# A change to a kernel

A Trainium2 kernel in Tile for eight cores. Each change is traced through the code before it is run; then its result is given, and at the end why.

## The inputs

From the reference program:

~~~python
kernel_name = 'mk_adaln_d1_jaxref_r8_0d9c51'
~~~

The reference program's inputs, by name, type and shape, before any split over the cores:

~~~text
L0_attn_x: bfloat16 [2, 1024, 256]
L0_attn_Wq: bfloat16 [256, 256]
L0_attn_bq: bfloat16 [256]
L0_attn_Wk: bfloat16 [256, 256]
L0_attn_bk: bfloat16 [256]
L0_attn_Wv: bfloat16 [256, 256]
L0_attn_bv: bfloat16 [256]
L0_attn_Wo: bfloat16 [256, 256]
L0_attn_bo: bfloat16 [256]
L0_ffn_gate_w: bfloat16 [32, 256]
L0_ffn_w1: bfloat16 [32, 256, 176]
L0_ffn_w2: bfloat16 [32, 176, 256]
L0_ffn_w3: bfloat16 [32, 256, 176]
L0_ffn_sw1: bfloat16 [256, 352]
L0_ffn_sw2: bfloat16 [352, 256]
L0_ffn_sw3: bfloat16 [256, 352]
L0_c: bfloat16 [2, 256]
L0_wmod: bfloat16 [256, 1536]
~~~

## The kernel

This version passes the check below. Lines that stand in the diff are not repeated here, as marked.

~~~python
import numpy as np
import concourse.bass as bass
import concourse.tile as tile
from concourse import mybir
import ml_dtypes
BF = mybir.dt.bfloat16
F32 = mybir.dt.float32
ACTF = mybir.ActivationFunctionType
ALU = mybir.AluOpType
AX = mybir.AxisListType
GROUPS = [list(range(8))]
NE = 32
NI = 176
CAP = 256.0
TINY = float(np.finfo(np.float32).tiny)
def input_shard_spec():
    ax = ("core_a", "core_b", "hbm")
    return {
        "L0_attn_Wq": (None, ax),
        "L0_attn_Wk": (None, ax),
        "L0_attn_Wv": (None, ax),
        "L0_attn_bq": (ax,),
        "L0_attn_bk": (ax,),
    }
def _tables():
    bf = ml_dtypes.bfloat16
    ratio = np.float32(2.0 ** (-8.0 / 16))
    slopes = (ratio ** np.arange(1, 17, dtype=np.float32)).astype(np.float32)
    dist = np.arange(1 - 1024, 1, dtype=np.float32)
    auxr = np.zeros((8, 7, 1024), np.float32)
    for g in range(8):
        auxr[g, 0] = 1.0
        for h in range(2):
            v = (np.float32(4.0) * slopes[2 * g + h] * dist).astype(np.float32)
            hi = v.astype(bf).astype(np.float32)
            r = v - hi
            mid = r.astype(bf).astype(np.float32)
            lo = r - mid
            auxr[g, 1 + 3 * h] = hi
            auxr[g, 2 + 3 * h] = mid
            auxr[g, 3 + 3 * h] = lo
    auxl = np.zeros((7, 128), np.float32)
    for h in range(2):
        q0, k0 = 32 * h, 64 + 32 * h
        auxl[0, q0 + 16:q0 + 19] = 1.0
        auxl[0, k0 + 19:k0 + 22] = 1.0
        auxl[1 + 3 * h, q0 + 19] = -1.0
        for i in range(3):
            auxl[1 + 3 * h + i, k0 + 16 + i] = 1.0
    cw = np.zeros((8, 2, 16), np.float32)
    for p in range(8):
        cw[p, 0, 0:8] = np.arange(8) < p
        cw[p, 1, 0:8] = 1.0
        cw[p, 1, 8:16] = np.arange(8) < p
    ident = np.eye(128, dtype=np.float32)
    neg = -30000.0
    mkk = np.tril(np.full((128, 128), neg, np.float32), -1)
    tri = np.triu(np.ones((128, 128), np.float32), 1)
    ones = np.ones((128, 128), np.float32)
    sel = np.zeros((128, 128), np.float32)
    for h in range(2):
        sel[32 * h:32 * h + 16, h] = 1.0
        sel[64 + 32 * h:64 + 32 * h + 16, 2 + h] = 1.0
    mats = np.stack([ident, mkk, ones, tri, sel, mkk.T], axis=1)
    cw = np.ascontiguousarray(np.broadcast_to(cw[:, None], (8, 128, 2, 16)))
    return auxr.astype(bf), auxl.astype(bf), cw, mats.astype(bf)
def kernel(tc, ins, outs):
    nc = tc.nc
    x = ins["L0_attn_x"]
    out = outs[0]
    auxr_np, auxl_np, cw_np, mats_np = _tables()
    auxr_d = nc.inline_tensor(auxr_np, name="auxrtab")
    auxl_d = nc.inline_tensor(auxl_np, name="auxltab")
    cw_d = nc.inline_tensor(cw_np, name="cwtab")
    negi_d = nc.inline_tensor(np.ascontiguousarray(np.broadcast_to(-np.arange(1, 33, dtype=np.float32), (128, 32))), name="negitab")
    mats_d = nc.inline_tensor(mats_np, name="matstab")
    from contextlib import ExitStack
    with ExitStack() as st:
        sb = st.enter_context(tc.sbuf_pool(name="sb", bufs=1))
# ... lines 80 to 88 stand in the diff
                inc = cc.remote_dma_broadcast_einops(dst, src, remote_sem=r, **kw)
                cc.wait_inc(r, inc, acquire=[dst])
        pid = nc.sync.partition_id()
        xo = sb.tile([128, 2, 256], BF, name="xo")
        nc.sync.dma_start(out=xo[:], in_=x[:, bass.ds(pid * 128, 128), :].rearrange("b p d -> p b d"))
        c2 = sb.tile([2, 256], BF, name="c2")
        nc.scalar.dma_start(out=c2[:], in_=ins["L0_c"][:, :])
        mats = sb.tile([128, 6, 128], BF, name="mats")
        nc.scalar.dma_start(out=mats[:], in_=mats_d[:, :, :])
        ident, mkk, ones, tri, sel, mkq = [mats[:, i, :] for i in range(6)]
        wmod = sb.tile([128, 2, 1536], BF, name="wmod")
        wmsrc = ins["L0_wmod"].rearrange("(j p) m -> p j m", p=128)
        nc.scalar.dma_start(out=wmod[:, :, 0:512], in_=wmsrc[:, :, 0:512])
        auxr = sb.tile([7, 1024], BF, name="auxr")
        nc.sync.dma_start(out=auxr[:], in_=auxr_d[bass.ds(pid, 1), :, :].rearrange("g p t -> p (g t)"))
        auxl = sb.tile([7, 128], BF, name="auxl")
        nc.scalar.dma_start(out=auxl[:], in_=auxl_d[:, :])
        brow = sb.tile([1, 2, 32], BF, name="brow")
        wqkv = sb.tile([128, 3, 2, 32], BF, name="wqkv")
        for i, n in enumerate(["Wq", "Wk", "Wv"]):
# ... lines 109 to 115 stand in the diff
        nc.sync.dma_start(out=bvc[:], in_=ins["L0_attn_bv"].rearrange("(j p) -> p j", p=128))
        bor = sb.tile([1, 256], BF, name="bor")
        nc.sync.dma_start(out=bor[:], in_=ins["L0_attn_bo"].rearrange("(o m) -> o m", o=1))
        gw = sb.tile([32, 256], BF, name="gw")
        nc.sync.dma_start(out=gw[:], in_=ins["L0_ffn_gate_w"][:, :])
        cwt = sb.tile([128, 2, 16], F32, name="cwt")
        nc.sync.dma_start(out=cwt[:], in_=cw_d[bass.ds(pid, 1), :, :, :].rearrange("g p a k -> p (g a) k"))
        negi = sb.tile([128, 32], F32, name="negi")
        nc.sync.dma_start(out=negi[:], in_=negi_d[:, :])
        w13 = sb.tile([128, 2, 32, 352], BF, name="w13")
        w2s = sb.tile([128, 47, 256], BF, name="w2s")
        sw13 = sb.tile([128, 2, 2, 352], BF, name="sw13")
        w2flat = ins["L0_ffn_w2"].rearrange("e i d -> (e i) d")
        def load_w13(e0):
            return [nc.sync.dma_start(
                out=w13[:, wi, e0:e0 + 8, :],
                in_=ins["L0_ffn_" + n][e0:e0 + 8].rearrange("e (p j) i -> p e (j i)", j=2))
                for wi, n in enumerate(["w1", "w3"])]
        def load_w2(c0):
            return [nc.sync.dma_start(out=w2s[:, c0:c0 + 11, :],
                                      in_=w2flat[c0 * 128:(c0 + 11) * 128, :].rearrange("(c p) d -> p c d", p=128))]
        for wi, n in enumerate(["sw1", "sw3"]):
            nc.sync.dma_start(out=sw13[:, wi], in_=ins["L0_ffn_" + n].rearrange("(p j) i -> p j i", j=2))
        nc.sync.dma_start(out=w2s[:, 44:46, :], in_=ins["L0_ffn_sw2"][0:256, :].rearrange("(c p) d -> p c d", p=128))
        nc.sync.dma_start(out=w2s[0:96, 46, :], in_=ins["L0_ffn_sw2"][256:352, :])
        mrk = sb.tile([1, 4], BF, name="mrk")
        def gated(slot, src, loads):
            m = nc.gpsimd.tensor_copy(out=mrk[:, slot:slot + 1], in_=src)
# ... lines 144 to 166 stand in the diff
        scT = sb.tile([128, 2, 2], BF, name="scT")
        nc.vector.tensor_copy(out=scT[:], in_=ptp[:, 0:8].rearrange("p (j k) -> p j k", j=2)[:, :, 0:2])
        pm1 = sm("pm1")
# ... lines 170 to 207 stand in the diff
                in_=wqkv[:, i].rearrange("p j (h r) -> p j h r", h=2))
# ... lines 209 to 295 stand in the diff
                        nc.tensor.matmul(sp[:, c0:c0 + w], lhsT=qT[b][:, qi * 128:(qi + 1) * 128], rhs=kT[b][:, h, c0:c0 + w], start=True, stop=True)
                    nc.vector.tensor_tensor(out=sp[:, n - 128:n], in0=sp[:, n - 128:n], in1=mkq, op=ALU.add)
                    mf = wk.tile([128, 1], F32, name="mf")
                    nc.vector.tensor_reduce(out=mf[:], in_=sp[:, 0:n], axis=AX.X, op=ALU.max)
                    c = 32 * h + 20
# ... lines 301 to 331 stand in the diff
                    nc.tensor.transpose(pcxv[:, t, 32 * h:32 * h + 17], cx[hs, t * 128:(t + 1) * 128], ident[hs, hs])
            for h in range(2):
                rlf = wk.tile([128, 8], F32, name="rl")
                nc.vector.reciprocal(out=rlf[:], in_=pcxv[:, :, 32 * h + 16])
# ... lines 336 to 418 stand in the diff
            mk = sb.tile([128, 32], BF, name="mk%d" % b)
            m8 = sb.tile([128, 8], F32, name="m8%d" % b)
# ... lines 421 to 458 stand in the diff
                    for j in range(2):
                        if gi == 16:
                            rhs = sw13[:, wi, j, :]
                        else:
                            rhs = w13[:, wi, 2 * gi:2 * gi + 2, j * NI:(j + 1) * NI]
# ... lines 464 to 469 stand in the diff
                    for k in range(2):
                        e = 2 * gi + k
                        nc.vector.scalar_tensor_tensor(out=hw[:, e * NI:(e + 1) * NI], in0=hh[:, 512 + k * NI:512 + (k + 1) * NI],
                                                       scalar=wg[b][:, e:e + 1], in1=s[:, k * NI:(k + 1) * NI], op0=ALU.mult, op1=ALU.mult)
            def tr(chunks):
                ptm = sm("ptm", BF)
# ... lines 476 to 527 stand in the diff
~~~

## The check

Each version is built for the chip and then run in the instruction-level simulator with its race detector on. The run must end, and the outputs must be finite and agree with the reference within bounds. A version can fail by a data race, a semaphore race, a deadlock, NaN or inf, wrong values, a read of memory that it has not written, or a refusal by the build. The simulator fills memory that was never written with NaN and refuses most reads of bytes that still belong to an earlier tile. Tile gives a tile its slot at its first write; tiles of one tag take their slots in the order in which the code first writes them, while other ready work may be reordered; a deadlock over slots is found when the kernel is built.

## Change 1, to the kernel above

~~~diff
--- before.py
+++ after.py
@@ -80,9 +80,9 @@
         wk = st.enter_context(tc.sbuf_pool(name="wk", bufs=2))
         ps = st.enter_context(tc.psum_pool(name="ps", bufs=1))
         def big(name):
-            return ps.tile([128, 1024], F32, name=name, tag="big", bufs=2)
+            return ps.tile([128, 1024], F32, name=name, tag="big", bufs=3)
         def sm(name, dt=F32):
-            return ps.tile([128, 512 if dt == F32 else 1024], dt, name=name, tag="sm", bufs=4)
+            return ps.tile([128, 512 if dt == F32 else 1024], dt, name=name, tag="sm", bufs=2)
         def coll(dst, src, **kw):
             with tc.collective(replica_groups=GROUPS, shared_outs=[dst], sems=1) as cc:
                 (r,) = cc.sems
@@ -109,7 +109,8 @@
             nc.sync.dma_start(out=wqkv[:, i], in_=ins["L0_attn_" + n].rearrange("(j p) m -> p j m", p=128))
         for i, n in enumerate(["bq", "bk"]):
             nc.sync.dma_start(out=brow[:, i, :], in_=ins["L0_attn_" + n].rearrange("(o m) -> o m", o=1))
-        nc.scalar.dma_start(out=wmod[:, :, 512:1536], in_=wmsrc[:, :, 512:1536])
+        def wload2():
+            nc.scalar.dma_start(out=wmod[:, :, 512:1536], in_=wmsrc[:, :, 512:1536])
         wo = sb.tile([128, 2, 256], BF, name="wo")
         nc.sync.dma_start(out=wo[:], in_=ins["L0_attn_Wo"].rearrange("(j p) m -> p j m", p=128))
         bvc = sb.tile([128, 2], BF, name="bvc")
@@ -144,23 +145,68 @@
             for fn, i in loads:
                 for d in fn(i):
                     tc.add_manual_dep(d.ins, m.ins.name, mybir.DependencyInfo(mybir.DependencyClass.Sync, mybir.DependencyReason.DATA), reason="weights behind the exchange")
+        done = {}
+        heap = []
+        def start(t, gen):
+            heap.append([t, len(heap), gen])
+        def run():
+            waiting = []
+            now = 0.0
+            while heap or waiting:
+                assert heap, [w[0] for w in waiting]
+                heap.sort(key=lambda e: (e[0], e[1]))
+                t, i, gen = heap.pop(0)
+                now = max(now, t)
+                try:
+                    r = next(gen)
+                except StopIteration:
+                    r = None
+                if isinstance(r, str):
+                    if r in done:
+                        heap.append([now, i, gen])
+                    else:
+                        waiting.append((r, i, gen))
+                elif r is not None:
+                    heap.append([now + r, i, gen])
+                for w in [w for w in waiting if w[0] in done]:
+                    waiting.remove(w)
+                    heap.append([now, w[1], w[2]])
+        def half(name, dt=F32):
+            t = big(name)
+            return t[:, 0:512] if dt == F32 else t[:].bitcast(dt)[:, 0:1024]
+        junk = sb.tile([1, 8], F32, name="junk")
+        nc.vector.memset(junk[:], 0.0)
+        nc.scalar.activation(junk[:], junk[:], ACTF.Tanh)
+        wqp = sb.tile([128, 2, 128], BF, name="wqp")
+        nc.vector.memset(wqp[:], 0.0)
         mhalf = sb.tile([128, 8], F32, name="mhalf")
         nc.vector.memset(mhalf[:], -0.5)
-        wqp = sb.tile([128, 2, 128], BF, name="wqp")
-        nc.vector.memset(wqp[:], 0.0)
+        euler = sb.tile([128, 32], F32, name="euler")
+        nc.vector.memset(euler[:], float(np.e))
         vau, kz = [], []
         for b in range(2):
-            z = sb.tile([128, 2, 1024], BF, name="kz%d" % b)
-            nc.gpsimd.memset(z[:], 0.0)
-            kz.append(z)
             v = sb.tile([128, 8, 2, 17], BF, name="vau%d" % b)
-            nc.gpsimd.memset(v[:], 1.0)
+            nc.vector.memset(v[:], 1.0)
             vau.append(v)
+            kz.append(sb.tile([128, 2, 1024], BF, name="kz%d" % b))
+        nc.gpsimd.memset(kz[0][:], 0.0)
+        wload2()
         th = sb.tile([2, 256], F32, name="th")
         nc.scalar.activation(th[:], c2[:], ACTF.Tanh, scale=0.5)
         sc = sb.tile([2, 256], BF, name="sc")
         nc.vector.scalar_tensor_tensor(out=th[:], in0=th[:], scalar=1.0, in1=c2[:], op0=ALU.add, op1=ALU.mult)
         nc.vector.tensor_scalar_mul(out=sc[:], in0=th[:], scalar1=0.5)
+        def rstd(dst, var):
+            nc.vector.tensor_scalar_add(out=dst, in0=var, scalar1=1e-5)
+            nc.gpsimd.tensor_tensor(out=dst, in0=dst, in1=mhalf[:, 0:dst.shape[1]], op=ALU.pow)
+        stt = sb.tile([128, 2, 6], F32, name="stt")
+        mv = sb.tile([128, 2, 2], F32, name="mv")
+        rs = sb.tile([128, 2], F32, name="rs")
+        for b in range(2):
+            nc.vector.bn_stats(out=stt[:, b, :], in_=xo[:, b, :])
+        for b in range(2):
+            nc.vector.bn_aggr(out=mv[:, b, :], in_=stt[:, b, :])
+        rstd(rs[:], mv[:, :, 1])
         ptp = sm("ptp", BF)
         for j in range(2):
             nc.tensor.transpose(ptp[:, 4 * j:4 * j + 2], sc[:, j * 128:(j + 1) * 128], ident[0:2, 0:2])
@@ -170,38 +216,33 @@
         for k in range(4):
             for j in range(2):
                 nc.tensor.matmul(pm1[:, 2 * k:2 * k + 2], lhsT=wmod[:, j, k * 128:(k + 1) * 128], rhs=scT[:, j, :], start=j == 0, stop=j == 1)
+        xn = sb.tile([128, 2, 256], BF, name="xn")
+        for b in range(2):
+            nc.vector.tensor_scalar(out=xn[:, b, :], in0=xo[:, b, :], scalar1=mv[:, b, 0:1], scalar2=rs[:, b:b + 1], op0=ALU.subtract, op1=ALU.mult)
         sac = sb.tile([128, 2, 2], F32, name="sac")
         cac = sb.tile([128, 2, 2], F32, name="cac")
         pm1v = pm1[:, 0:8].rearrange("p (k j r) -> p k j r", k=2, j=2)
         nc.vector.tensor_copy(out=sac[:], in_=pm1v[:, 0])
         nc.vector.tensor_scalar_add(out=cac[:], in0=pm1v[:, 1], scalar1=1.0)
-        def layernorm(src, dst, nt, tag):
-            stt = sb.tile([128, nt, 6], F32, name="stt" + tag)
-            mv = sb.tile([128, nt, 2], F32, name="mv" + tag)
-            rs = sb.tile([128, nt], F32, name="rs" + tag)
-            for t in range(nt):
-                nc.vector.bn_stats(out=stt[:, t, :], in_=src(t))
-                nc.vector.bn_aggr(out=mv[:, t, :], in_=stt[:, t, :])
-            nc.vector.tensor_scalar_add(out=rs[:], in0=mv[:, :, 1], scalar1=1e-5)
-            nc.gpsimd.tensor_tensor(out=rs[:], in0=rs[:], in1=mhalf[:, 0:nt], op=ALU.pow)
-            for t in range(nt):
-                nc.vector.tensor_scalar(out=dst(t), in0=src(t), scalar1=mv[:, t, 0:1], scalar2=rs[:, t:t + 1], op0=ALU.subtract, op1=ALU.mult)
         hTall = []
         for b in range(2):
-            xn = sb.tile([128, 256], BF, name="xn%d" % b)
-            layernorm(lambda t: xo[:, b, :], lambda t: xn[:], 1, "a%d" % b)
-            pt = sm("pt", BF)
+            pt = half("pt", BF)
             hTo = sb.tile([128, 2, 128], BF, name="hTo%d" % b)
             for j in range(2):
-                nc.tensor.transpose(pt[:, j * 128:(j + 1) * 128], xn[:, j * 128:(j + 1) * 128], ident)
-            nc.vector.tensor_scalar(out=hTo[:, 0, :], in0=pt[:, 0:128], scalar1=cac[:, 0, b:b + 1], scalar2=sac[:, 0, b:b + 1], op0=ALU.mult, op1=ALU.add)
-            nc.scalar.activation(hTo[:, 1, :], pt[:, 128:256], ACTF.Identity, scale=cac[:, 1, b:b + 1], bias=sac[:, 1, b:b + 1])
+                nc.tensor.transpose(pt[:, j * 128:(j + 1) * 128], xn[:, b, j * 128:(j + 1) * 128], ident)
+            for j in range(2):
+                if (j + b) % 2 == 0:
+                    nc.vector.tensor_scalar(out=hTo[:, j, :], in0=pt[:, j * 128:(j + 1) * 128], scalar1=cac[:, j, b:b + 1], scalar2=sac[:, j, b:b + 1], op0=ALU.mult, op1=ALU.add)
+                else:
+                    nc.scalar.activation(hTo[:, j, :], pt[:, j * 128:(j + 1) * 128], ACTF.Identity, scale=cac[:, j, b:b + 1], bias=sac[:, j, b:b + 1])
             ha = sb.tile([128, 8, 256], BF, name="hTall%d" % b)
+            hTall.append((ha, hTo))
+        def gather_h(b):
+            ha, hTo = hTall[b]
             coll(ha[:], hTo[:].rearrange("p j t -> p (j t)"), repeat="R p f -> S p R f")
-            hTall.append(ha)
-        pw = ps.tile([128, 512], F32, name="pw", tag="sm", bufs=4)
-        for i in range(14):
-            nc.tensor.matmul(pw[:], lhsT=ident, rhs=mats[:, 0:4, :], start=True, stop=True)
+        gather_h(0)
+        nc.gpsimd.memset(kz[1][:], 0.0)
+        gather_h(1)
         for i in range(2):
             nc.vector.tensor_copy(
                 out=wqp[:, :, 64 * i:64 * i + 64].rearrange("p j (h r) -> p j h r", h=2)[:, :, :, 0:16],
@@ -209,87 +250,102 @@
             nc.vector.tensor_copy(
                 out=auxl[0:1, 64 * i:64 * i + 64].rearrange("p (h r) -> p h r", h=2)[:, :, 0:16],
                 in_=brow[:, i, :].rearrange("p (h r) -> p h r", h=2))
-        gated(0, hTall[1][0:1, 0, 0:1], [(load_w13, 0), (load_w13, 8)])
-        qT, kT = [], []
+        pw = big("pw")
+        for i in range(8):
+            nc.tensor.matmul(pw[:, 0:512], lhsT=ident, rhs=mats[:, 0:4, :], start=True, stop=True)
+        scB = sb.tile([128, 2, 2, 128], BF, name="scB")
+        gab = sb.tile([128, 2, 2, 256], F32, name="gab")
+        sbc = sb.tile([128, 2, 2], F32, name="sbc")
+        cbc = sb.tile([128, 2, 2], F32, name="cbc")
+        gT = sb.tile([128, 2, 32], BF, name="gT")
+        bop = sb.tile([1, 256], BF, name="bop")
+        gs = sb.tile([128, 2, 256], F32, name="gs")
+        g2 = sb.tile([128, 2, 256], F32, name="g2")
+        for j in range(2):
+            nc.vector.tensor_copy(out=scB[:, j], in_=scT[:, j, :].unsqueeze(2).to_broadcast([128, 2, 128]))
+        def gains(gi, off):
+            pg = half("pg")
+            for b in range(2):
+                for j in range(2):
+                    nc.tensor.matmul(pg[:, b * 256:(b + 1) * 256], lhsT=scB[:, j, b], rhs=wmod[:, j, off:off + 256], start=j == 0, stop=j == 1)
+            pgv = pg.rearrange("p (b d) -> p b d", b=2)
+            nc.vector.tensor_scalar_mul(out=g2[:], in0=pgv, scalar1=2.0)
+            nc.vector.tensor_scalar(out=gs[:], in0=g2[:], scalar1=0.0, scalar2=-0.5, op0=ALU.is_ge, op1=ALU.add)
+            nc.vector.scalar_tensor_tensor(out=g2[:], in0=g2[:], scalar=-1.0, in1=g2[:], op0=ALU.mult, op1=ALU.max)
+            nc.vector.scalar_tensor_tensor(out=gab[:, gi], in0=g2[:], scalar=0.5, in1=gs[:], op0=ALU.max, op1=ALU.mult)
+        def mod2():
+            gains(0, 512)
+            yield 1.5
+            pm2 = half("pm2")
+            for k, off in enumerate([768, 1024]):
+                for jd in range(2):
+                    for j in range(2):
+                        nc.tensor.matmul(pm2[:, (2 * k + jd) * 2:(2 * k + jd) * 2 + 2],
+                                         lhsT=wmod[:, j, off:off + 256].rearrange("p (q j) -> p j q", j=2)[:, jd, :],
+                                         rhs=scT[:, j, :], start=j == 0, stop=j == 1)
+            pm2v = pm2[:, 0:8].rearrange("p (k j r) -> p k j r", k=2, j=2)
+            nc.vector.tensor_copy(out=sbc[:], in_=pm2v[:, 0])
+            nc.vector.tensor_scalar_add(out=cbc[:], in0=pm2v[:, 1], scalar1=1.0)
+            pgt = half("pgt", BF)
+            for j in range(2):
+                nc.tensor.transpose(pgt[:, j * 32:(j + 1) * 32], gw[:, :].rearrange("e (q j) -> e j q", j=2)[:, j, :], ident[0:32, 0:32])
+            nc.vector.tensor_copy(out=gT[:], in_=pgt[:, 0:64].rearrange("p (j e) -> p j e", j=2))
+            pbo = half("pbo")
+            for j in range(2):
+                nc.tensor.matmul(pbo[0:1, 0:256], lhsT=bvc[:, j:j + 1], rhs=wo[:, j, :], start=j == 0, stop=False)
+            nc.tensor.matmul(pbo[0:1, 0:256], lhsT=ones[0:1, 0:1], rhs=bor[:, :], start=False, stop=True)
+            nc.vector.tensor_copy(out=bop[:], in_=pbo[0:1, 0:256])
+            yield 1.0
+        def mod3():
+            gains(1, 1280)
+            yield 1.0
+        ENG = [mybir.EngineType.PE, mybir.EngineType.Activation, mybir.EngineType.DVE]
+        qT = [sb.tile([128, 1024], BF, name="qk%d" % b) for b in range(2)]
+        kT = kz
         sq = [sb.tile([128, 1024], BF, name="sq%d" % b) for b in range(2)]
-        for b in range(2):
-            q = sb.tile([128, 1024], BF, name="qk%d" % b)
-            k = kz[b]
+        oks = [sb.tile([1, 1], mybir.dt.int32, name="ok%d" % b) for b in range(2)]
+        def qkv(b):
+            ha = hTall[b][0]
             for hf in range(2):
                 cs = slice(hf * 512, hf * 512 + 512)
-                pqk = sm("pqk")
-                nc.tensor.matmul(pqk[:], lhsT=auxl[:, :], rhs=auxr[:, cs], start=True, stop=False)
+                pqk = half("pqk")
+                nc.tensor.matmul(pqk, lhsT=auxl[:, :], rhs=auxr[:, cs], start=True, stop=False)
                 for j in range(2):
-                    nc.tensor.matmul(pqk[:].rearrange("p (r t) -> p r t", r=4), lhsT=wqp[:, j, :],
-                                     rhs=hTall[b][:, 4 * hf:4 * hf + 4, j * 128:(j + 1) * 128], start=False, stop=j == 1)
-                nc.vector.tensor_copy(out=q[:, cs], in_=pqk[:])
-                nc.scalar.activation(sq[b][:, cs], pqk[:], ACTF.Square)
-                nc.scalar.copy(k[0:32, 0, cs], pqk[64:96, :])
-                nc.vector.tensor_copy(out=k[32:64, 1, cs], in_=pqk[96:128, :])
-            pv = sm("pv")
+                    nc.tensor.matmul(pqk.rearrange("p (r t) -> p r t", r=4), lhsT=wqp[:, j, :],
+                                     rhs=ha[:, 4 * hf:4 * hf + 4, j * 128:(j + 1) * 128], start=False, stop=j == 1)
+                nc.vector.tensor_copy(out=qT[b][:, cs], in_=pqk)
+                nc.scalar.copy(kT[b][0:32, 0, cs], pqk[64:96, :])
+                nc.vector.tensor_copy(out=kT[b][32:64, 1, cs], in_=pqk[96:128, :])
+                yield 0.7
+            pv = half("pv")
             for t in range(8):
                 for j in range(2):
-                    nc.tensor.matmul(pv[:, t * 32:(t + 1) * 32], lhsT=hTall[b][:, t, j * 128:(j + 1) * 128], rhs=wqkv[:, 2, j], start=j == 0, stop=j == 1)
+                    nc.tensor.matmul(pv[:, t * 32:(t + 1) * 32], lhsT=ha[:, t, j * 128:(j + 1) * 128], rhs=wqkv[:, 2, j], start=j == 0, stop=j == 1)
             nc.vector.tensor_copy(out=vau[b][:, :, :, 0:16], in_=pv[:, 0:256].rearrange("p (t h r) -> p t h r", t=8, h=2))
-            qT.append(q)
-            kT.append(k)
-        ENG = [mybir.EngineType.PE, mybir.EngineType.Activation, mybir.EngineType.DVE]
+            done["qkv%d" % b] = 1
         def scores_ok(b):
-            pn = sm("pn")
+            yield "qkv%d" % b
+            nc.vector.tensor_tensor(out=sq[b][:], in0=qT[b][:], in1=qT[b][:], op=ALU.mult)
+            yield 0.8
+            pn = half("pn")
             for t in range(8):
                 nc.tensor.matmul(pn[:, t * 4:t * 4 + 4], lhsT=sq[b][:, t * 128:(t + 1) * 128], rhs=sel[:, 0:4], start=True, stop=True)
             mx = sb.tile([128, 2], BF, name="mx%d" % b)
             nc.vector.tensor_reduce(out=mx[:], in_=pn[:, 0:32].rearrange("p (t w h) -> p w t h", w=2, h=2), axis=AX.XY, op=ALU.max)
+            yield 0.8
             for w in range(2):
                 nc.tensor.matmul(pn[0:1, 128 + w * 128:256 + w * 128], lhsT=mx[:, w:w + 1], rhs=ident, start=True, stop=True)
             m1 = sb.tile([1, 2], F32, name="m1%d" % b)
             nc.vector.tensor_reduce(out=m1[:], in_=pn[0:1, 128:384].rearrange("p (w t) -> p w t", w=2), axis=AX.X, op=ALU.max)
-            ok = sb.tile([1, 1], mybir.dt.int32, name="ok%d" % b)
             nc.vector.scalar_tensor_tensor(out=m1[:, 0:1], in0=m1[:, 0:1], scalar=1.0, in1=m1[:, 1:2], op0=ALU.mult, op1=ALU.mult)
-            nc.vector.tensor_scalar(out=ok[:], in0=m1[:, 0:1], scalar1=57600.0, scalar2=None, op0=ALU.is_le)
-            return ok
-        def attend(b, q, ctx):
-            pT = {}
-            pctx, pcv = {}, {}
-            for h in range(2):
-                pctx[h] = sm("pctx")
-                pcv[h] = pctx[h][:, 0:136].rearrange("p (t r) -> p t r", t=8)
-            combos = [[(0, 0)], [(0, 1), (0, 7)], [(0, 2), (0, 6)], [(0, 3), (0, 5)], [(0, 4), (1, 4)],
-                      [(1, 0)], [(1, 1), (1, 7)], [(1, 2), (1, 6)], [(1, 3), (1, 5)]]
-            for ci, combo in enumerate(combos):
-                sp = big("sp")
-                p = wk.tile([128, 1024], BF, name="pT%d" % ci, tag="pT%d" % ci, bufs=1)
-                off = 0
-                for h, ki in combo:
-                    n = 1024 - ki * 128
-                    pT[(h, ki)] = p[:, off:off + n]
-                    c0 = 0
-                    while c0 < n:
-                        w = min(n - c0, 512 - (off + c0) % 512)
-                        first = c0 == 0
-                        nc.tensor.matmul(sp[:, off + c0:off + c0 + w], lhsT=kT[b][:, h, ki * 128:(ki + 1) * 128],
-                                         rhs=q[:, ki * 128 + c0:ki * 128 + c0 + w], start=True, stop=not first)
-                        if first:
-                            nc.tensor.matmul(sp[:, off:off + 128], lhsT=ident, rhs=mkk, start=False, stop=True)
-                        c0 += w
-                    off += n
-                nc.scalar.activation(p[:, 0:off], sp[:, 0:off], ACTF.Exp, scale=0.25)
-                if ci in (4, 8):
-                    h = 0 if ci == 4 else 1
-                    for qi in range(8):
-                        for kk in range(qi + 1):
-                            nc.tensor.matmul(pcv[h][:, qi, :], lhsT=pT[(h, kk)][:, (qi - kk) * 128:(qi - kk + 1) * 128],
-                                             rhs=vau[b][:, kk, h, :], start=kk == 0, stop=kk == qi)
-                    rl = wk.tile([128, 8], F32, name="rl")
-                    nc.vector.reciprocal(out=rl[:], in_=pcv[h][:, :, 16])
-                    nc.vector.tensor_tensor(out=ctx[:, :, 16 * h:16 * h + 16], in0=pcv[h][:, :, 0:16],
-                                            in1=rl[:].unsqueeze(2).to_broadcast([128, 8, 16]), op=ALU.mult)
-        def attend_true_max(b, ctx):
+            nc.vector.tensor_scalar(out=oks[b][:], in0=m1[:, 0:1], scalar1=57600.0, scalar2=None, op0=ALU.is_le)
+            done["ok%d" % b] = 1
+        def attend_true_max(b, ctx, pcs):
+            sp = big("sp")
             mcol = wk.tile([128, 8, 128], BF, name="mcol", bufs=1)
             nc.vector.memset(mcol[:], 0.0)
             for h in range(2):
                 for qi in range(8):
-                    sp = big("sp")
                     n = (qi + 1) * 128
                     for c0 in range(0, n, 512):
                         w = min(512, n - c0)
@@ -301,31 +357,26 @@
                     nc.vector.tensor_copy(out=mcol[:, qi, c:c + 1], in_=mf[:])
                     nc.vector.tensor_tensor(out=mcol[:, qi, c + 1:c + 2], in0=mf[:], in1=mcol[:, qi, c:c + 1], op=ALU.subtract)
             for hf in range(2):
-                pmx = sm("pmx")
                 for t in range(4):
-                    nc.tensor.matmul(pmx[:, t * 128:(t + 1) * 128], lhsT=mcol[:, 4 * hf + t, :], rhs=ident, start=True, stop=True)
+                    nc.tensor.matmul(sp[:, t * 128:(t + 1) * 128], lhsT=mcol[:, 4 * hf + t, :], rhs=ident, start=True, stop=True)
                 hs = slice(hf * 512, hf * 512 + 512)
-                nc.vector.tensor_tensor(out=qT[b][:, hs], in0=qT[b][:, hs], in1=pmx[:], op=ALU.subtract)
-            pcs = [sm("pcs") for _ in range(2)]
-            for h in range(2):
-                for ki in range(8):
-                    sp = big("sp")
-                    k0 = ki * 128
-                    for c0 in range(k0 // 512 * 512, 1024, 512):
-                        c1 = max(c0, k0)
-                        nc.tensor.matmul(sp[:, c1:c0 + 512], lhsT=kT[b][:, h, k0:k0 + 128], rhs=qT[b][:, c1:c0 + 512], start=True, stop=True)
-                    nc.vector.tensor_tensor(out=sp[:, k0:k0 + 128], in0=sp[:, k0:k0 + 128], in1=mkk, op=ALU.add)
-                    p = wk.tile([128, 1024], BF, name="pTs", tag="pT%d" % (ki % 2), bufs=1)
-                    nc.scalar.activation(p[:, k0:1024], sp[:, k0:1024], ACTF.Exp, scale=0.25)
-                    for c0 in range(k0 // 512 * 512, 1024, 512):
-                        c1 = max(c0, k0)
-                        nc.tensor.matmul(pcs[c0 // 512][32 * h:32 * h + 17, c1 - c0:512], lhsT=vau[b][:, ki, h, :], rhs=p[:, c1:c0 + 512], start=ki == 0, stop=ki == 4 * (c0 // 512) + 3)
+                nc.vector.tensor_tensor(out=qT[b][:, hs], in0=qT[b][:, hs], in1=sp[:, 0:512], op=ALU.subtract)
             cx = wk.tile([64, 1024], BF, name="cx", bufs=1)
-            for h in range(2):
-                for c in range(2):
-                    nc.vector.tensor_copy(out=cx[32 * h:32 * h + 17, c * 512:c * 512 + 512], in_=pcs[c][32 * h:32 * h + 17, :])
-            pcx = sm("pcx", BF)
-            pcxv = pcx[:].rearrange("p (t r) -> p t r", t=8)
+            for c in range(2):
+                for h in range(2):
+                    for ki in range(4 * c + 4):
+                        k0 = ki * 128
+                        q0 = max(c * 512, k0)
+                        n = c * 512 + 512 - q0
+                        nc.tensor.matmul(sp[:, 0:n], lhsT=kT[b][:, h, k0:k0 + 128], rhs=qT[b][:, q0:q0 + n], start=True, stop=True)
+                        if q0 == k0:
+                            nc.vector.tensor_tensor(out=sp[:, 0:128], in0=sp[:, 0:128], in1=mkk, op=ALU.add)
+                        p = wk.tile([128, 1024], BF, name="pTs", tag="pT%d" % (7 + ki % 2), bufs=1)
+                        nc.scalar.activation(p[:, 0:n], sp[:, 0:n], ACTF.Exp, scale=0.25)
+                        nc.tensor.matmul(pcs[32 * h:32 * h + 17, q0 - c * 512:512], lhsT=vau[b][:, ki, h, :], rhs=p[:, 0:n], start=ki == 0, stop=ki == 4 * c + 3)
+                    nc.vector.tensor_copy(out=cx[32 * h:32 * h + 17, c * 512:c * 512 + 512], in_=pcs[32 * h:32 * h + 17, :])
+            pcx = sp[:].bitcast(BF)
+            pcxv = pcx[:, 0:512].rearrange("p (t r) -> p t r", t=8)
             for t in range(8):
                 for h in range(2):
                     hs = slice(32 * h, 32 * h + 17)
@@ -336,83 +387,107 @@
                 nc.vector.tensor_tensor(out=ctx[:, :, 16 * h:16 * h + 16], in0=pcxv[:, :, 32 * h:32 * h + 16],
                                         in1=rlf[:].unsqueeze(2).to_broadcast([128, 8, 16]), op=ALU.mult)
         ctxs = [sb.tile([128, 8, 32], BF, name="ctx%d" % b) for b in range(2)]
-        def attention(b):
-            with tc.high_priority():
-                ok = scores_ok(b)
-            attend(b, qT[b], ctxs[b])
-            okr = nc.values_load(ok[0:1, 0:1], engines=ENG)
+        COMBOS = [[(0, 0)], [(0, 1), (0, 7)], [(0, 2), (0, 6)], [(0, 3), (0, 5)], [(0, 4), (1, 4)],
+                  [(1, 0)], [(1, 1), (1, 7)], [(1, 2), (1, 6)], [(1, 3), (1, 5)]]
+        def attend(b):
+            q, ctx = qT[b], ctxs[b]
+            yield "qkv%d" % b
+            if b:
+                yield "exp0"
+            pT = {}
+            pctx = sm("pctx")
+            pcv = [pctx[:, 136 * h:136 * h + 136].rearrange("p (t r) -> p t r", t=8) for h in range(2)]
+            def scores(ci):
+                sp = big("sp")
+                off = 0
+                for h, ki in COMBOS[ci]:
+                    n = 1024 - ki * 128
+                    c0 = 0
+                    while c0 < n:
+                        w = min(n - c0, 512 - (off + c0) % 512)
+                        first = c0 == 0
+                        nc.tensor.matmul(sp[:, off + c0:off + c0 + w], lhsT=kT[b][:, h, ki * 128:(ki + 1) * 128],
+                                         rhs=q[:, ki * 128 + c0:ki * 128 + c0 + w], start=True, stop=not first)
+                        if first:
+                            nc.tensor.matmul(sp[:, off:off + 128], lhsT=ident, rhs=mkk, start=False, stop=True)
+                        c0 += w
+                    off += n
+                p = wk.tile([128, 1024], BF, name="pT%d" % ci, tag="pT%d" % ci, bufs=1)
+                nc.scalar.activation(p[:, 0:off], sp[:, 0:off], ACTF.Exp, scale=0.25)
+                off = 0
+                for h, ki in COMBOS[ci]:
+                    pT[(h, ki)] = p[:, off:off + 1024 - ki * 128]
+                    off += 1024 - ki * 128
+            def values(h, q0, q1):
+                for qi in range(q0, q1):
+                    for kk in range(qi + 1):
+                        nc.tensor.matmul(pcv[h][:, qi, :], lhsT=pT[(h, kk)][:, (qi - kk) * 128:(qi - kk + 1) * 128],
+                                         rhs=vau[b][:, kk, h, :], start=kk == 0, stop=kk == qi)
+                if q1 == 8:
+                    rl = wk.tile([128, 8], F32, name="rl")
+                    nc.vector.reciprocal(out=rl[:], in_=pcv[h][:, :, 16])
+                    nc.vector.tensor_tensor(out=ctx[:, :, 16 * h:16 * h + 16], in0=pcv[h][:, :, 0:16],
+                                            in1=rl[:].unsqueeze(2).to_broadcast([128, 8, 16]), op=ALU.mult)
+            for ci in range(9):
+                scores(ci)
+                yield 0.95
+                if ci == 6:
+                    values(0, 0, 5)
+                elif ci == 7:
+                    values(0, 5, 8)
+            done["exp%d" % b] = 1
+            yield 0.5 if b else 1.2
+            values(1, 0, 5)
+            yield 0.3
+            values(1, 5, 8)
+            yield "ok%d" % b
+            yield 0.3
+            okr = nc.values_load(oks[b][0:1, 0:1], engines=ENG)
             with tc.If(okr < 1):
-                attend_true_max(b, ctxs[b])
-        scB = sb.tile([128, 2, 2, 128], BF, name="scB")
-        gab = sb.tile([128, 2, 2, 256], F32, name="gab")
-        sbc = sb.tile([128, 2, 2], F32, name="sbc")
-        cbc = sb.tile([128, 2, 2], F32, name="cbc")
-        gT = sb.tile([128, 2, 32], BF, name="gT")
-        bop = sb.tile([1, 256], BF, name="bop")
-        def mod2():
-            for j in range(2):
-                nc.vector.tensor_copy(out=scB[:, j], in_=scT[:, j, :].unsqueeze(2).to_broadcast([128, 2, 128]))
-            gs = sb.tile([128, 2, 256], F32, name="gs")
-            g2 = sb.tile([128, 2, 256], F32, name="g2")
-            for gi, off in enumerate([512, 1280]):
-                pg = sm("pg")
-                for b in range(2):
-                    for j in range(2):
-                        nc.tensor.matmul(pg[:, b * 256:(b + 1) * 256], lhsT=scB[:, j, b], rhs=wmod[:, j, off:off + 256], start=j == 0, stop=j == 1)
-                pgv = pg[:].rearrange("p (b d) -> p b d", b=2)
-                nc.vector.tensor_scalar_mul(out=g2[:], in0=pgv, scalar1=2.0)
-                nc.vector.tensor_scalar(out=gs[:], in0=g2[:], scalar1=0.0, scalar2=-0.5, op0=ALU.is_ge, op1=ALU.add)
-                nc.vector.scalar_tensor_tensor(out=g2[:], in0=g2[:], scalar=-1.0, in1=g2[:], op0=ALU.mult, op1=ALU.max)
-                nc.vector.scalar_tensor_tensor(out=gab[:, gi], in0=g2[:], scalar=0.5, in1=gs[:], op0=ALU.max, op1=ALU.mult)
-            pm2 = sm("pm2")
-            for k, off in enumerate([768, 1024]):
-                for jd in range(2):
-                    for j in range(2):
-                        nc.tensor.matmul(pm2[:, (2 * k + jd) * 2:(2 * k + jd) * 2 + 2],
-                                         lhsT=wmod[:, j, off:off + 256].rearrange("p (q j) -> p j q", j=2)[:, jd, :],
-                                         rhs=scT[:, j, :], start=j == 0, stop=j == 1)
-            pm2v = pm2[:, 0:8].rearrange("p (k j r) -> p k j r", k=2, j=2)
-            nc.vector.tensor_copy(out=sbc[:], in_=pm2v[:, 0])
-            nc.vector.tensor_scalar_add(out=cbc[:], in0=pm2v[:, 1], scalar1=1.0)
-            pgt = sm("pgt", BF)
-            for j in range(2):
-                nc.tensor.transpose(pgt[:, j * 32:(j + 1) * 32], gw[:, :].rearrange("e (q j) -> e j q", j=2)[:, j, :], ident[0:32, 0:32])
-            nc.vector.tensor_copy(out=gT[:], in_=pgt[:, 0:64].rearrange("p (j e) -> p j e", j=2))
-            pbo = sm("pbo")
-            for j in range(2):
-                nc.tensor.matmul(pbo[0:1, 0:256], lhsT=bvc[:, j:j + 1], rhs=wo[:, j, :], start=j == 0, stop=False)
-            nc.tensor.matmul(pbo[0:1, 0:256], lhsT=ones[0:1, 0:1], rhs=bor[:, :], start=False, stop=True)
-            nc.vector.tensor_copy(out=bop[:], in_=pbo[0:1, 0:256])
+                attend_true_max(b, ctxs[b], pctx)
+            done["ctx%d" % b] = 1
         x1 = sb.tile([128, 2, 256], F32, name="x1")
         h2T = [sb.tile([128, 2, 128], BF, name="h2T%d" % b) for b in range(2)]
         wg = [sb.tile([128, 32], F32, name="wg%d" % b) for b in range(2)]
         cna = [sb.tile([128, 8, 32], BF, name="cna%d" % b) for b in range(2)]
         def mid(b):
+            yield "ctx%d" % b
             cr = sb.tile([128, 8, 32], BF, name="cr%d" % b)
             coll(cr[:], ctxs[b][:], rearrange="R p S f -> S p R f")
             if b == 0:
                 gated(1, cr[0:1, 0, 0:1], [(load_w2, 0), (load_w2, 11), (load_w13, 16)])
+            yield 2.0
             cT = sb.tile([128, 256], BF, name="cT%d" % b)
-            pct = sm("pct", BF)
+            pct = half("pct", BF)
             for j in range(2):
                 nc.tensor.transpose(pct[:, j * 128:(j + 1) * 128], cr[:, 4 * j:4 * j + 4, :].rearrange("p r f -> p (r f)"), ident)
             nc.vector.tensor_copy(out=cT[:], in_=pct[:, 0:256])
-            po = sm("po")
+            yield 0.7
+            po = half("po")
             nc.tensor.matmul(po[:, 0:256], lhsT=ones[0:1, :], rhs=bop[:, :], start=True, stop=False)
             for j in range(2):
                 nc.tensor.matmul(po[:, 0:256], lhsT=cT[:, j * 128:(j + 1) * 128], rhs=wo[:, j, :], start=False, stop=j == 1)
             xx = x1[:, b, :]
             nc.vector.tensor_tensor(out=xx, in0=po[:, 0:256], in1=gab[:, 0, b, :], op=ALU.mult)
             nc.vector.tensor_tensor(out=xx, in0=xx, in1=xo[:, b, :], op=ALU.add)
+            stt = sb.tile([128, 6], F32, name="sttb%d" % b)
+            mv = sb.tile([128, 2], F32, name="mvb%d" % b)
+            rs = sb.tile([128, 1], F32, name="rsb%d" % b)
+            nc.vector.bn_stats(out=stt[:], in_=xx)
+            nc.vector.bn_aggr(out=mv[:], in_=stt[:])
+            rstd(rs[:], mv[:, 1:2])
             xn2 = sb.tile([128, 2, 128], BF, name="xn2%d" % b)
-            layernorm(lambda t: xx, lambda t: xn2[:].rearrange("p j q -> p q j"), 1, "b%d" % b)
-            pt2 = sm("pt2", BF)
+            nc.vector.tensor_scalar(out=xn2[:].rearrange("p j q -> p q j"), in0=xx, scalar1=mv[:, 0:1], scalar2=rs[:], op0=ALU.subtract, op1=ALU.mult)
+            yield 2.7
+            pt2 = half("pt2", BF)
             for j in range(2):
                 nc.tensor.transpose(pt2[:, j * 128:(j + 1) * 128], xn2[:, j, :], ident)
             for j in range(2):
                 nc.vector.tensor_scalar(out=h2T[b][:, j, :], in0=pt2[:, j * 128:(j + 1) * 128],
                                         scalar1=cbc[:, j, b:b + 1], scalar2=sbc[:, j, b:b + 1], op0=ALU.mult, op1=ALU.add)
-            plg = sm("plg")
+            done["h2T%d" % b] = 1
+            yield 0.9
+            plg = half("plg")
             for j in range(2):
                 nc.tensor.matmul(plg[:, 0:32], lhsT=h2T[b][:, j, :], rhs=gT[:, j, :], start=j == 0, stop=j == 1)
             ew = sb.tile([128, 32], F32, name="ew%d" % b)
@@ -421,38 +496,48 @@
             nm = sb.tile([128, 1], F32, name="nm%d" % b)
             ssum = sb.tile([128, 1], F32, name="ssum%d" % b)
             key = sb.tile([128, 32], F32, name="key%d" % b)
-            nc.vector.tensor_reduce(out=nm[:], in_=plg[:, 0:32], axis=AX.X, op=ALU.max, negate=True)
-            nc.scalar.activation(ew[:], plg[:, 0:32], ACTF.Exp, bias=nm[:], accum_out=ssum[:])
+            nc.vector.tensor_reduce(out=nm[:], in_=plg[:, 0:32], axis=AX.X, op=ALU.max)
+            nc.vector.tensor_scalar(out=ew[:], in0=plg[:, 0:32], scalar1=nm[:], scalar2=None, op0=ALU.subtract)
+            nc.gpsimd.tensor_tensor(out=ew[:], in0=euler[:], in1=ew[:], op=ALU.pow)
+            nc.vector.tensor_reduce(out=ssum[:], in_=ew[:], axis=AX.X, op=ALU.add)
             nc.vector.reciprocal(out=ssum[:], in_=ssum[:])
             nc.vector.tensor_scalar(out=ew[:], in0=ew[:], scalar1=ssum[:], scalar2=None, op0=ALU.mult)
             nc.vector.scalar_tensor_tensor(out=key[:], in0=ew[:], scalar=TINY, in1=negi[:], op0=ALU.is_lt, op1=ALU.mult)
             nc.vector.tensor_tensor(out=key[:], in0=key[:], in1=ew[:], op=ALU.add)
             nc.vector.max(out=m8[:], in_=key[:])
             nc.vector.tensor_scalar(out=mk[:], in0=key[:], scalar1=m8[:, 5:6], scalar2=None, op0=ALU.is_ge)
-            pcn = sm("pcn")
+            yield 2.2
+            pcn = half("pcn")
             nc.tensor.matmul(pcn[:, 0:32], lhsT=ones, rhs=mk[:], start=True, stop=True)
+            nc.tensor.matmul(pcn[:, 32:64], lhsT=tri, rhs=mk[:], start=True, stop=True)
             cnt = sb.tile([128, 32], BF, name="cnt%d" % b)
+            bas = sb.tile([128, 32], F32, name="bas%d" % b)
+            bas2 = sb.tile([128, 32], F32, name="basl%d" % b)
             nc.vector.tensor_copy(out=cnt[:], in_=pcn[:, 0:32])
-            nc.tensor.matmul(pcn[:, 32:64], lhsT=tri, rhs=mk[:], start=True, stop=True)
+            nc.vector.tensor_copy(out=bas2[:], in_=pcn[:, 32:64])
             coll(cna[b][:], cnt[:], repeat="R p f -> S p R f")
             if b == 0:
                 gated(2, cna[b][0:1, 0, 0:1], [(load_w13, 24), (load_w2, 22), (load_w2, 33)])
             nc.vector.tensor_tensor(out=wg[b][:], in0=ew[:], in1=mk[:], op=ALU.mult)
-            bas = sb.tile([128, 32], F32, name="bas%d" % b)
+            yield 1.8
             tmpc = sb.tile([128, 32, 8 + 8 * b], F32, name="tmpc%d" % b)
             for bb in range(b + 1):
                 nc.vector.tensor_tensor(out=tmpc[:, :, 8 * bb:8 * bb + 8], in0=cna[bb][:].rearrange("p r e -> p e r"),
                                         in1=cwt[:, b, 8 * bb:8 * bb + 8].unsqueeze(1).to_broadcast([128, 32, 8]), op=ALU.mult)
             nc.vector.tensor_reduce(out=bas[:], in_=tmpc[:], axis=AX.X, op=ALU.add)
-            nc.vector.tensor_tensor(out=bas[:], in0=pcn[:, 32:64], in1=bas[:], op=ALU.add)
+            nc.vector.tensor_tensor(out=bas[:], in0=bas2[:], in1=bas[:], op=ALU.add)
             nc.vector.scalar_tensor_tensor(out=wg[b][:], in0=bas[:], scalar=CAP, in1=wg[b][:], op0=ALU.is_lt, op1=ALU.mult)
+            done["wg%d" % b] = 1
         every = sb.tile([128, 2, 8, 256], BF, name="every")
         def experts(b):
-            y = sm("y")
+            yield "h2T%d" % b
+            if b:
+                yield "moe0"
             hw = wk.tile([128, 34 * NI], BF, name="hw")
-            order = [16] + list(range(16))
-            ndone = 0
+            y = None
             hts = {}
+            st8 = {"n": 0}
+            slots = {}
             def l1(gi):
                 hh = big("hh")
                 for wi in range(2):
@@ -464,6 +549,9 @@
                         nc.tensor.matmul(hh[:, wi * 512:wi * 512 + 352], lhsT=h2T[b][:, j, :], rhs=rhs, start=j == 0, stop=j == 1)
                 s = wk.tile([128, 352], BF, name="silu", bufs=3)
                 nc.scalar.activation(s[:], hh[:, 0:352], ACTF.Silu)
+                slots[gi] = (hh, s)
+            def gate(gi):
+                hh, s = slots.pop(gi)
                 if gi == 16:
                     nc.vector.tensor_tensor(out=hw[:, 32 * NI:34 * NI], in0=hh[:, 512:864], in1=s[:], op=ALU.mult)
                 else:
@@ -476,52 +564,81 @@
                 hTm = wk.tile([128, 4, 128], BF, name="hTm", bufs=6)
                 for i, c in enumerate(chunks):
                     hts[c] = hTm[:, i, :]
-                for i, c in enumerate(chunks):
                     w = min(128, 34 * NI - c * 128)
                     nc.tensor.transpose(ptm[0:w, i * 128:(i + 1) * 128], hw[:, c * 128:c * 128 + w], ident)
-                w = min(128, 34 * NI - chunks[-1] * 128)
-                if w < 128:
-                    for i, c in enumerate(chunks):
-                        ww = min(128, 34 * NI - c * 128)
-                        nc.scalar.copy(hTm[0:ww, i, :], ptm[0:ww, i * 128:(i + 1) * 128])
+                if min(128, 34 * NI - chunks[-1] * 128) < 128:
+                    n = len(chunks) - 1
+                    nc.scalar.copy(hTm[:, 0:n, :], ptm[:, 0:n * 128].rearrange("p (c t) -> p c t", t=128))
+                    nc.scalar.copy(hTm[0:96, n, :], ptm[0:96, n * 128:(n + 1) * 128])
                 else:
                     nc.scalar.copy(hTm[:, 0:len(chunks), :], ptm[:, 0:len(chunks) * 128].rearrange("p (c t) -> p c t", t=128))
-            state = {"n": 0}
             def l2(chunks):
                 for c in chunks:
                     w = min(128, 34 * NI - c * 128)
-                    nc.tensor.matmul(y[:, 0:256], lhsT=hts[c][0:w, :], rhs=w2s[0:w, c, :], start=state["n"] == 0, stop=state["n"] == 46)
-                    state["n"] += 1
+                    nc.tensor.matmul(y[:, 0:256], lhsT=hts[c][0:w, :], rhs=w2s[0:w, c, :], start=st8["n"] == 0, stop=st8["n"] == 46)
+                    st8["n"] += 1
             l1(16)
+            gate(16)
+            yield 0.6
             l1(0)
-            tr([44, 45, 46])
-            pend = [[44, 45, 46]]
+            yield 0.6
+            l1(1)
+            yield "wg%d" % b
+            if b:
+                yield "y0"
+            y = sm("y")
+            gate(0)
+            pend = []
             avail = 0
-            for gi in range(1, 17):
+            for gi in range(2, 19):
                 if gi < 16:
                     l1(gi)
-                while (avail + 4) * 128 <= gi * 2 * NI:
-                    ch = list(range(avail, avail + 4))
+                if gi - 1 < 16:
+                    gate(gi - 1)
+                if gi == 2:
+                    tr([44, 45, 46])
+                    pend.append([44, 45, 46])
+                ready = min(gi - 1, 16)
+                new = []
+                while (avail + 4) * 128 <= ready * 2 * NI:
+                    new.append(list(range(avail, avail + 4)))
+                    avail += 4
+                for ch in new:
                     tr(ch)
-                    pend.append(ch)
-                    avail += 4
-                    if len(pend) > 1:
-                        l2(pend.pop(0))
+                if pend:
+                    l2(pend.pop(0))
+                pend += new
+                if gi == 15:
+                    done["moe%d" % b] = 1
+                yield 1.05
             while pend:
                 l2(pend.pop(0))
-            assert avail == 44, avail
+            assert avail == 44 and st8["n"] == 47, (avail, st8)
+            yield 0.3
             yo = wk.tile([128, 256], F32, name="yo")
             ob = wk.tile([128, 256], BF, name="ob")
             nc.vector.tensor_tensor(out=yo[:], in0=y[:, 0:256], in1=gab[:, 1, b, :], op=ALU.mult)
             nc.vector.tensor_tensor(out=ob[:], in0=yo[:], in1=x1[:, b, :], op=ALU.add)
+            done["y%d" % b] = 1
             coll(every[:, b], ob[:], repeat="R p f -> S p R f")
             ov = out[b].rearrange("(r p) d -> p r d", p=128)
             nc.sync.dma_start(out=ov[:, 0:4], in_=every[:, b, 0:4, :])
             nc.scalar.dma_start(out=ov[:, 4:8], in_=every[:, b, 4:8, :])
-        mod2()
-        attention(0)
-        mid(0)
-        attention(1)
-        mid(1)
-        experts(0)
-        experts(1)
+        def w_first():
+            gated(0, hTall[1][0][0:1, 0, 0:1], [(load_w13, 0), (load_w13, 8)])
+            yield 0.1
+        with tc.manual_schedule():
+            start(18.0, mod2())
+            start(20.0, qkv(0))
+            start(22.0, w_first())
+            start(22.5, scores_ok(0))
+            start(23.9, qkv(1))
+            start(21.5, attend(0))
+            start(25.5, scores_ok(1))
+            start(25.0, attend(1))
+            start(28.0, mod3())
+            start(30.0, mid(0))
+            start(30.0, mid(1))
+            start(30.0, experts(0))
+            start(30.0, experts(1))
+            run()
~~~

### Trace

**Step 1. The hunks in order.**
- Tags: `big` 2 to 3 bufs, `sm` 4 to 2 bufs (PSUM).
- The `wmod[:, :, 512:1536]` load becomes `wload2()`.
- New `start`/`run` event list and `half`. New tiles `junk`, `euler`. `kz`/`vau` memsets move. `rstd` is split out, with joint `stt`, `mv`, `rs`.
- Prologue: `xn` becomes one tile, `pt` comes from `half`, `gather_h` is split, `pw` goes to `big`.
- `mod2`/`mod3`/`qkv`/`scores_ok` become generators; `sq` is computed from `qT`.
- `attend_true_max` uses one `sp` and `pctx`. `attend` puts both heads in one `pctx`.
- `mid`: softmax on GpSimd with `pow`, and `bas2`.
- `experts`: `l1`/`gate` split.
- Tail: `tc.manual_schedule()` with thirteen `start` calls.

**Step 2. PSUM space.** `big` is 1024 × 4 = 4096 bytes, so 3 slots are 12 KiB. `sm` is 2 KiB × 2 = 4 KiB, in F32 or BF. The sum is 16384 bytes, and the Trainium skill gives 16 KiB per partition in eight banks. It fits exactly. `half` takes the first bank of a big tile: 512 F32, or 1024 BF after the bitcast.

**Step 3. Is `wmod` written before its later columns are read?** `wload2()` is called before `th`. The first reader of columns 512 and up is `gains(0, 512)`, inside `mod2`, run by `run()` at the end. `pm1` reads only 0:512. The load is traced first.

**Step 4. The event list, by hand.** `qkv(0)` runs at 20.0, 20.7, 21.4 and sets `qkv0`. `attend(0)` starts at 21.5, goes through nine yields of 0.95 and sets `exp0` at 30.05. `scores_ok(0)` runs at 22.5, 23.3, 24.1 and sets `ok0`. `attend(0)` continues at 31.25 and 31.55, meets `ok0`, and runs the If at 31.85, setting `ctx0`. `qkv(1)` sets `qkv1` at 25.3, and `scores_ok(1)` ends at 27.1. `attend(1)` waits for `exp0`, sets `exp1` at 38.6 and reaches its If at about 39.7. `mid(0)` sets `h2T0` at 37.25, runs `pcn` and its collective at 40.35, and sets `wg0` at 42.15. Every awaited string (`qkv`, `exp0`, `ok`, `ctx`, `h2T`, `moe0`, `wg`, `y0`) has a setter whose own waits come earlier, so `assert heap` holds.

**Step 5. Can three `big` slots jam?** Tiles live across a yield are `pn` (one yield of `scores_ok`) and `hh` in `slots`. `experts(0)` runs `l1(16)`, `gate(16)` at 37.25, `l1(0)` at 37.85 and `l1(1)` at 38.45, then waits for `wg0`. From 38.45 to 42.15 two slots are held. In that window `attend(1)` needs one `sp`, its If needs one `sp` (now a single tile for the whole body), and `mid(0)` needs `plg` or `pcn`. Each finishes its accesses before its yield; `pcn` does so because `bas2` copies columns 32:64 out. The third slot therefore turns over. Both `pn` tiles are gone by 27.1.

In the steady loop, `l1(gi)` beside the held `hh(gi-1)` makes two, and `gate(gi-1)` returns to one. At gi = 15 `moe0` is set with `hh15` held; `experts(1)` adds `hh16`, frees it, then holds `hh0`, and `gate(15)` falls 1.05 later, before its `l1(1)` at 1.2. The peak is two. No point in traced order needs a fourth slot.

**Step 6. Two `sm` slots.** The tiles are `ptp`, `pm1`, `pctx` of b = 0, `pctx` of b = 1, then `ptm` and `y`. The first `pctx` is finished at the 31.85 If and the second at 39.7. `ptm` first appears after `wg0` at 42.15. Then `ptm` for [44,45,46] takes one slot, `y` the other at its first `l2`, and later `ptm` tiles rotate through the first. `experts(1)` has `yield "y0"` before its own `y`, so `y` never meets a live other `y`. This one does not jam.

**Step 7. Chunk counts.** 34 × 176 = 5984, so chunk 46 has 96 columns; chunk 44 starts at 5632 = 32 × 176, written by `gate(16)`. At gi = 2, `ready` = 1 gives 352 < 512, so nothing new. At gi = 3, 704 ≥ 512 gives chunks 0–3, all gated. At gi = 9, 2816 gives up to 20. At gi = 16, 5280 gives 40; at gi = 17, 5632 gives 44. Total 44 + 3 = 47, with start at n = 0 and stop at 46. `hTm` has six buffers and few pending groups. The last group copies two full chunks and 96 rows, and `l2` reads `[0:w]` only.

**Step 8. Weights before reads.** `w_first` at 22.0 loads experts 0–15. `gated(1)` at 31.85 loads experts 16–23 and chunks 0–21. `gated(2)` at 40.35 loads the rest. `experts(0)` before 42.15 reads only `sw13` and experts 0–3. No read is traced ahead of its load.

**Step 9. `pctx` with two heads in one bank.** Columns are 0:136 and 136:272. The skill warns that a second group's `first_mm` clears the bits of an open group in the bank. Each `qi` group runs its `kk` loop to stop before the next begins, and no other writer uses that bank, so no group is open when bits clear. The DVE read of head 0 against PE writes of head 1 shares a bank; Tile's bank-level dependency orders it.

**Step 10. The true-max body.** For c = 1, ki = 0: q0 = 512, n = 512, start over the full bank at quadrant h. ki = 7: q0 = 896, n = 128, writing 384:512, with stop at 4 + 3. Head 0 is in quadrant 0, head 1 in quadrant 1. The tags `pT7`/`pT8` were last read by `values(1, 5, 8)`, traced before the If. The bf16 transposes have 17 columns; the odd tail zeroes column 17 of each run, which nobody reads.

**Step 11. `pT` reuse between batches.** `attend(1)` writes `pT0` after `exp0`; head 0's last read is `values(0, 5, 8)` at ci = 7. `pT4` and above are read by `values(1, ...)` until 31.55, while `attend(1)` reaches ci = 4 at 33.85. Traced order is sound.

**Step 12. GpSimd operands.** `nc.gpsimd.tensor_tensor(... in0=euler[:], in1=ew[:], op=ALU.pow)` has all operands in SBUF; the PSUM subtract is on VectorE, with one PSUM tensor. The exponent is at most 0, so results lie in [0, 1] and the sum is at least 1. `nm` lost `negate` and the op is `subtract`: the sign agrees. `pow` on GpSimd was already used with `mhalf`.

**Step 13. `sq` from rounded `qT`.** It changes only the threshold test; both branches give a softmax. `qT` is altered only inside the If, after `ok`.

**Step 14. Weighing.** No fault was met. The riskiest new access is the third `big` slot while `experts(0)` holds `hh0` and `hh1` across the If of `attend(1)`; the single `sp = big("sp")` in `attend_true_max` and the `bas2` copy close it. What remains is how the builder treats collectives and Ifs under the manual schedule, where a deadlock would be the likeliest failure. The forecast is a pass.

Verdict before the run: it passes the check (chance of passing: 77 in 100).

### Result

The version passed the check.

## Why change 1 passed

A near version deadlocked:

~~~text
concourse.bass_interp.DeadlockException: Deadlock detected!
Tile sp_1062 (needed by I-1059, BassTileConditionalBlock from kernel.py::452) is waiting for a slot of tag 'big' of pool 'ps' (bufs=3); only 2 of that tag's slots are held (by hh_1008, hh_982), but this control-flow block can't start until as many are free as its body uses.
If the tiles on a line above must be live at the same time, raise bufs= for their tag or give some of them another tag.
Core 0, ins I-1338, InstRemoteDMABroadcastHostgenTriggerAnt from kernel.py::89 deadlocked waiting for instruction I-1334, InstTensorTensor from kernel.py::393 to complete in instruction I-1338
[cut]
~~~

From that version to this one (the hunks that bear on the fault; 2 others are left out):

~~~diff
--- before.py
+++ after.py
@@ -341,10 +341,10 @@
             nc.vector.tensor_scalar(out=oks[b][:], in0=m1[:, 0:1], scalar1=57600.0, scalar2=None, op0=ALU.is_le)
             done["ok%d" % b] = 1
-        def attend_true_max(b, ctx):
+        def attend_true_max(b, ctx, pcs):
+            sp = big("sp")
             mcol = wk.tile([128, 8, 128], BF, name="mcol", bufs=1)
             nc.vector.memset(mcol[:], 0.0)
             for h in range(2):
                 for qi in range(8):
-                    sp = big("sp")
                     n = (qi + 1) * 128
                     for c0 in range(0, n, 512):
@@ -358,29 +358,23 @@
                     nc.vector.tensor_tensor(out=mcol[:, qi, c + 1:c + 2], in0=mf[:], in1=mcol[:, qi, c:c + 1], op=ALU.subtract)
             for hf in range(2):
-                pmx = half("pmx")
                 for t in range(4):
-                    nc.tensor.matmul(pmx[:, t * 128:(t + 1) * 128], lhsT=mcol[:, 4 * hf + t, :], rhs=ident, start=True, stop=True)
+                    nc.tensor.matmul(sp[:, t * 128:(t + 1) * 128], lhsT=mcol[:, 4 * hf + t, :], rhs=ident, start=True, stop=True)
                 hs = slice(hf * 512, hf * 512 + 512)
-                nc.vector.tensor_tensor(out=qT[b][:, hs], in0=qT[b][:, hs], in1=pmx, op=ALU.subtract)
-            pcb = big("pcb")
-            pcs = [pcb[:, 0:512], pcb[:, 512:1024]]
-            for h in range(2):
-                for ki in range(8):
-                    sp = big("sp")
-                    k0 = ki * 128
-                    for c0 in range(k0 // 512 * 512, 1024, 512):
-                        c1 = max(c0, k0)
-                        nc.tensor.matmul(sp[:, c1:c0 + 512], lhsT=kT[b][:, h, k0:k0 + 128], rhs=qT[b][:, c1:c0 + 512], start=True, stop=True)
-                    nc.vector.tensor_tensor(out=sp[:, k0:k0 + 128], in0=sp[:, k0:k0 + 128], in1=mkk, op=ALU.add)
-                    p = wk.tile([128, 1024], BF, name="pTs", tag="pT%d" % (7 + ki % 2), bufs=1)
-                    nc.scalar.activation(p[:, k0:1024], sp[:, k0:1024], ACTF.Exp, scale=0.25)
-                    for c0 in range(k0 // 512 * 512, 1024, 512):
-                        c1 = max(c0, k0)
-                        nc.tensor.matmul(pcs[c0 // 512][32 * h:32 * h + 17, c1 - c0:512], lhsT=vau[b][:, ki, h, :], rhs=p[:, c1:c0 + 512], start=ki == 0, stop=ki == 4 * (c0 // 512) + 3)
+                nc.vector.tensor_tensor(out=qT[b][:, hs], in0=qT[b][:, hs], in1=sp[:, 0:512], op=ALU.subtract)
             cx = wk.tile([64, 1024], BF, name="cx", bufs=1)
-            for h in range(2):
-                for c in range(2):
-                    nc.vector.tensor_copy(out=cx[32 * h:32 * h + 17, c * 512:c * 512 + 512], in_=pcs[c][32 * h:32 * h + 17, :])
-            pcx = half("pcx", BF)
+            for c in range(2):
+                for h in range(2):
+                    for ki in range(4 * c + 4):
+                        k0 = ki * 128
+                        q0 = max(c * 512, k0)
+                        n = c * 512 + 512 - q0
+                        nc.tensor.matmul(sp[:, 0:n], lhsT=kT[b][:, h, k0:k0 + 128], rhs=qT[b][:, q0:q0 + n], start=True, stop=True)
+                        if q0 == k0:
+                            nc.vector.tensor_tensor(out=sp[:, 0:128], in0=sp[:, 0:128], in1=mkk, op=ALU.add)
+                        p = wk.tile([128, 1024], BF, name="pTs", tag="pT%d" % (7 + ki % 2), bufs=1)
+                        nc.scalar.activation(p[:, 0:n], sp[:, 0:n], ACTF.Exp, scale=0.25)
+                        nc.tensor.matmul(pcs[32 * h:32 * h + 17, q0 - c * 512:512], lhsT=vau[b][:, ki, h, :], rhs=p[:, 0:n], start=ki == 0, stop=ki == 4 * c + 3)
+                    nc.vector.tensor_copy(out=cx[32 * h:32 * h + 17, c * 512:c * 512 + 512], in_=pcs[32 * h:32 * h + 17, :])
+            pcx = sp[:].bitcast(BF)
             pcxv = pcx[:, 0:512].rearrange("p (t r) -> p t r", t=8)
             for t in range(8):
@@ -451,5 +445,5 @@
             okr = nc.values_load(oks[b][0:1, 0:1], engines=ENG)
             with tc.If(okr < 1):
-                attend_true_max(b, ctxs[b])
+                attend_true_max(b, ctxs[b], pctx)
             done["ctx%d" % b] = 1
         x1 = sb.tile([128, 2, 256], F32, name="x1")
~~~

The weakest place is `with tc.If(okr < 1):` for batch 1, traced at 39.7. `experts(0)` then holds two `big` tiles, from `l1(0)` and `l1(1)`, and their `gate` calls follow `yield "wg%d" % b`, met at 42.15.

The near run shows this: `sp_1062` waits, "only 2 of that tag's slots are held (by hh_1008, hh_982)", and the block "can't start until as many are free as its body uses". One of `bufs=3` was free, but that body used many `big` tiles (`sp`, `pmx`, `pcb` and `pcx`), so it needed at least two. Its release lay behind it: `gate(0)` and `gate(1)` come later in the manual order.

The passing body takes one tile, `sp = big("sp")`. The max scores, the transposed `mcol`, the second scores and `pcx` all use it, and the sums go into `pctx`, an `sm` tile the batch already holds. One free slot suffices. The deciding rule, that a conditional block reserves all its slots before it starts, comes from the message.

The `y0` lines are outside the printed hunks. They keep batch 1's `y` from taking the second `sm` slot while batch 0's is live; without them a jam is likely. The message's later line, a remote-broadcast trigger waiting on I-1334, is likely a consequence.

On a chip. No chip run of this version is shown, and a pass in the simulator leaves that open.

The trace in hindsight. Step 5 decided it: "its If needs one `sp` (now a single tile for the whole body)" beside two held `hh`. It did not state the block-entry rule, which the message supplies.

Step 5 is false in "In that window attend(1) needs one `sp`": its nine `scores` calls are traced from 30.05 to 37.65, before 38.45. It is also false in "`mid(0)` needs `plg` or `pcn`": `plg` is at 38.15, so only `pcn`, at 40.35, is inside; `pct` of `mid(1)`, at 41.7, was missed. The slot count survives.

Step 9 is false in "no other writer uses that bank": `attend_true_max(b, ctxs[b], pctx)` writes it through `pcs`, after `values(1, 5, 8)`.

The pass settles the doubt in step 14 about Ifs and collectives under the manual schedule, in the simulator.

To carry over. When a manual schedule places a conditional block while other work holds slots of a pool tag, count the slots of that tag the whole block body uses against those free at its entry, and, if too few are free, check that the holders' release does not come after the block.
